# A change to a kernel

A Trainium2 kernel in raw Bass. Each change is traced through the code before it is run; then its result is given, and at the end why.

## The inputs

The reference program's inputs, by name, type and shape:

~~~text
x: float32 [64, 32, 256]
cond_2048: float32 [64, 256]
L0_cond_W_ih: float32 [256, 768]
L0_cond_W_hh: float32 [256, 768]
L0_cond_b_ih: float32 [768]
L0_cond_b_hh: float32 [768]
L0_attn_Wq: float32 [2048, 256]
L0_attn_Wk: float32 [2048, 256]
L0_attn_Wv: float32 [2048, 256]
L0_attn_Wo: float32 [256, 2048]
L0_attn_gq: float32 [128]
L0_attn_gk: float32 [128]
L0_cond2_b: float32 [256]
L0_ffn_w_gate: float32 [1024, 256]
L0_ffn_w_up: float32 [1024, 256]
L0_ffn_w_down: float32 [256, 1024]
L0_ffn_ln_weight: float32 [1024]
L1_cond_W_emb: float32 [256, 512]
L1_cond_b_emb: float32 [512]
L1_cond_g_norm: float32 [256]
L1_cond_W_qkv: float32 [256, 768]
L1_cond_g_q: float32 [16]
L1_cond_g_k: float32 [16]
L1_cond_W_out: float32 [256, 256]
L1_attn_gamma: float32 [256]
L1_attn_Wq: float32 [256, 2048]
L1_attn_Wkv: float32 [256, 256]
L1_attn_Wo: float32 [2048, 256]
L1_ffn_w_fc: float32 [1024, 256]
L1_ffn_w_proj: float32 [256, 1024]
~~~

## The kernel

This version passes the check below. Parts that the changes do not touch are left out, as marked.

~~~python
from contextlib import ExitStack
import numpy as np
import concourse.bass as bass
from concourse import mybir
F32 = mybir.dt.float32
BF16 = mybir.dt.bfloat16
I32 = mybir.dt.int32
ALU = mybir.AluOpType
ACT = mybir.ActivationFunctionType
AX = mybir.AxisListType
P = 128
B, T, D = 64, 32, 256
KD = D // P
H, HD = 16, 128
CD = 16
F = 1024
KF = F // P
GB = P // T
NA = 8
BA = B // NA
TA = BA * T
GA = TA // P
# ... lines 23 to 32 stand in the diff
SHRINKS = np.linspace(0.4, 1.0, 16)
NS = len(SHRINKS)
PIECES = 8
PC = NBLK * BLK // PIECES
PB = NBLK // PIECES
GROUPS = (range(0, 6), range(6, 11), range(11, 16))
BY_DVE = (2, 1, 1)
# ... lines 40 to 45 left out
class Tally:
    def __init__(self, sem, per_trip):
        self.sem, self.per_trip, self.n = sem, per_trip, 0
    def raised_by(self, ins):
        self.n += 1
        ins.then_inc(self.sem, 1)
        return ins
    def at(self, trip, n):
        return trip * self.per_trip + n
    def end_trip(self):
        assert self.n == self.per_trip, (self.sem, self.n, self.per_trip)
        self.n = 0
def layers(nc, io, out):
    with ExitStack() as ctx:
        def sb(name, shape, dt=F32):
            return ctx.enter_context(nc.sbuf_tensor(name, shape, dt))
        def sem(name):
            return ctx.enter_context(nc.semaphore(name))
        def tally(name, per_trip):
            return Tally(sem(name), per_trip)
        ident = sb("ident", [P, P])
        ident_bf = sb("ident_bf", [P, P], BF16)
        ones = sb("ones", [P, P])
        minus_half = sb("minus_half", [P, P])
# ... lines 70 to 74 left out
        cols = sb("cols", [P, 18])
        kmask = sb("kmask", [P, 10])
        w_big = sb("w_big", [P, 4, KD * H * HD])
        gru_mem = sb("gru_mem", [P, 2 * H * TA])
        work = sb("work", [P, 13312])
        probs_t = sb("probs_t", [P, H, P])
        x_res = sb("x_res", [P, 2 * GA, D])
        x_in_buf, x1 = x_res[:, 0:GA, :], x_res[:, GA:2 * GA, :]
# ... lines 83 to 93 left out
        stats = sb("stats", [P, 448])
        psum = ctx.enter_context(nc.psum_tensor("psum", [P, 8, 512], F32))
        def bank(b):
            return psum[:, b, :]
# ... lines 98 to 103 left out
        GK0, B0, BE0, GN0, GM0, WM0 = 0, 2, 4, 8, 10, 12
# ... lines 105 to 137 left out
        def per_block(ap):
# ... lines 139 to 153 stand in the diff
        y_t = work[:, 11264:11776].rearrange("p (k n) -> p k n", k=KD)
        y_tok = work[:, 11776:12288].rearrange("p (g n) -> p g n", g=GA)
# ... lines 156 to 183 left out
        c_p = work[:, 6656:7168]
        c_o = work[:, 7168:7424].rearrange("p (k n) -> p k n", k=KD)
# ... lines 186 to 191 stand in the diff
        l_bn = stats[:, 272:272 + 6 * GA].rearrange("p (g n) -> p g n", g=GA)
        l_mean, l_var, l_d, l_ms, l_r, l_b = (stats[:, 288 + GA * j:288 + GA * (j + 1)] for j in range(6))
# ... lines 194 to 215 left out
        const_on = tally("const_on", 0)
        raw_sum_on, raw_sum_all, prep_step = tally("raw_sum_on", 0), tally("raw_sum_all", 0), tally("prep_step", 0)
# ... lines 218 to 224 left out
        w5_out, w5_again = sem("w5_out"), sem("w5_again")
        film_sum = tally("film_sum", 0)
        h_on, h_kept, rz_sum, cand_sum, rz_on, cand_on, cand_in, carry_on = \
# ... lines 228 to 239 stand in the diff
                ("wo_sum", GA), ("x1_on", GA), ("x1_turned", 1), ("xt_on", 1), ("conv_on", 2 * T), ("y_turned", 1),
# ... lines 241 to 245 left out
        pads_on, w_out_on = tally("pads_on", 0), tally("w_out_on", 0)
# ... lines 247 to 266 left out
        def rows_of(c):
            return first_rows if isinstance(c, int) and c == 0 else x_c
        def ffn1(c):
# ... lines 270 to 277 stand in the diff
            return 5 - g
# ... lines 279 to 385 left out
        def _(pe):
# ... lines 387 to 444 left out
            def emb():
                pe.wait_ge(emb_in, 16)
                for m in range(4):
                    for k in range(KD):
                        mm = pe.matmul(bank(6)[:, m * B:(m + 1) * B], w_emb[:, (k * 4 + m) * P:(k * 4 + m + 1) * P],
# ... lines 450 to 486 stand in the diff
                pe.wait_ge(v_in, 16 * unit + 16)
                for n in range(PAIRS):
                    g, half = n // 2, n % 2
                    if n >= 2:
                        pe.wait_ge(ot_on.sem, unit * PAIRS + n - 1)
# ... lines 492 to 495 left out
                    mm.then_inc(pv_sum.sem, 1)
            def gate_up(c, n):
                g, half = n // 2, n % 2
                for j, w in ((0, gate_q), (1, up_q)):
                    if n:
                        pe.wait_ge((sil_on, hid_on)[j].sem, 2 * GA * c + n)
                    for k in range(KD):
                        mm = pe.matmul(bank(6 + j), yq_t[:, k, g * P:(g + 1) * P], w[:, k, half * 512:(half + 1) * 512],
                                       start=(k == 0), stop=(k == KD - 1))
                    mm.then_inc(gu_sum.sem, 1)
# ... lines 506 to 521 left out
            def turn_x1(c):
                pe.wait_ge(x1_on.sem, GA * c + GA)
                for k in range(KD):
                    for g in range(GA):
                        mm = pe.transpose(bank(7)[:, k * TA + g * P:k * TA + (g + 1) * P],
                                          x1[:, g, k * P:(k + 1) * P], ident[:])
                mm.then_inc(x1_turned.sem, 1)
# ... lines 529 to 541 left out
                mm.then_inc(yq_turned.sem, 1)
# ... lines 543 to 604 stand in the diff
                    qk_tiles(i + 1, 0, (5,))
                if ffn:
# ... lines 607 to 623 stand in the diff
                    pe.wait_ge(proj_kept.sem, UNITS * TILES)
# ... lines 625 to 628 left out
                    down_turn(c, 1)
# ... lines 630 to 643 stand in the diff
            chunk(NA - 1, True, True, False)
# ... lines 645 to 877 left out
            pe.wait_ge(x2_on.sem, NA * GA)
# ... lines 879 to 885 left out
        @block.scalar
# ... lines 887 to 893 stand in the diff
                    t = 4 * quad + step
                    act.wait_ge(rz_sum.sem, t + 1)
                    act.activation(gates, rz(u)[:, :, s, :], ACT.Tanh, scale=0.5).then_inc(rz_on.sem, 1)
# ... lines 897 to 922 left out
            def keep_values(pair, half):
                for n in (2 * half, 2 * half + 1):
                    act.wait_ge(v_sum.sem, V_TILES * pair + n + 1)
                    if not (isinstance(pair, int) and pair == 0 and half == 0):
                        act.wait_ge(v_out[n % 2], 32 * (2 * pair + half))
                    act.activation(v_stage[:, n % 2, :], bank(4 + n), ACT.Copy).then_inc(v_kept.sem, 1)
# ... lines 929 to 952 left out
            def squares(quad, g):
                part = w5_tmp[:, g, BY_DVE[g]:len(GROUPS[g]), :]
                act.wait_ge(rest_pool.sem, quad * REST + REST_END[g])
                act.activation(part, part, ACT.Square).then_inc(sq_act.sem, 1)
# ... lines 957 to 963 left out
            act.wait_ge(rest_dve.sem, 3 * PIECES)
            act.activation(w5_tmp[:, 2, 0:5, :], w5_tmp[:, 2, 0:5, :], ACT.Square).then_inc(sq_act.sem, 1)
            act.wait_ge(const_in, 16 * 6)
# ... lines 967 to 998 stand in the diff
            def keep_outputs(unit, u, tiles):
                for n in tiles:
                    g, half = n // 2, n % 2
                    act.wait_ge(pv_sum.sem, unit * PAIRS + n + 1)
                    h0 = u * HU + half * HT
                    act.activation(o_t[:, h0:h0 + HT, g * P:(g + 1) * P],
                                   bank(4 + n % 2).rearrange("p (h n) -> p h n", h=HT), ACT.Copy).then_inc(ot_on.sem, 1)
            def silu(c, n):
                act.wait_ge(gu_sum.sem, 4 * GA * c + 2 * n + 1)
                if n:
                    act.wait_ge(hid_on.sem, 2 * GA * c + n)
                g = n // 2
                act.activation(sil, bank(6), ACT.Silu, scale=gate_a[:, g:g + 1]).then_inc(sil_on.sem, 1)
# ... lines 1012 to 1016 left out
            def keep_hidden(c, g):
# ... lines 1018 to 1020 left out
                act.activation(hq_t.rearrange("p f n -> p (f n)"), bank_bf(6), ACT.Copy).then_inc(hqt_on.sem, 1)
            def keep_x1(c):
                act.wait_ge(x1_turned.sem, c + 1)
                act.activation(x_t.rearrange("p k n -> p (k n)"), bank(7), ACT.Copy).then_inc(xt_on.sem, 1)
            def keep_y(c):
                act.wait_ge(y_turned.sem, c + 1)
                act.activation(y_tok.rearrange("p g n -> p (g n)"), bank(6), ACT.Copy).then_inc(ytok_on.sem, 1)
            def keep_yq(c):
                act.wait_ge(yq_turned.sem, c + 1)
                act.activation(yq_t.rearrange("p k n -> p (k n)"), bank_bf(7)[:, 0:KD * TA], ACT.Copy)\
# ... lines 1031 to 1037 stand in the diff
                for dst, src in ((w_qkv, "W_qkv"), (w_kv, "W_kv"), (wq1, "Wq1"), (wo1, "Wo1")):
                    act.dma_start(dst, io[src]).then_inc(wb_in, 16)
# ... lines 1040 to 1071 stand in the diff
                        raw_sum_on.raised_by(act.activation(dst.rearrange("p a b -> p (a b)"), raw[j], ACT.Abs,
                                                            accum_out=abs_sums[:, j:j + 1]))
                    act.wait_ge(w5_out, 16 * len(W5_PARTS))
# ... lines 1075 to 1109 stand in the diff
                    silu(c, 2)
# ... lines 1111 to 1116 left out
            def keep_w5(tiles):
                for n in tiles:
                    act.wait_ge(w5_turned.sem, n + 1)
                    src = bank(2 + n % 2).rearrange("p (j n) -> p j n", j=4)
                    if n < 4:
                        dst = fc_t[:, :, 2 * n * P:(2 * n + 2) * P].rearrange("p k (o n) -> p o k n", o=2)
                        src = src.rearrange("p (o k) n -> p o k n", o=2)
                    else:
                        o, f0 = (n - 4) // 2, 4 * (n % 2)
                        dst = proj_t[:, f0:f0 + 4, o * P:(o + 1) * P]
# ... lines 1127 to 1207 left out
            def chunk1(i, cond, rot, ffn, prep, late):
# ... lines 1209 to 1255 left out
                    apply_norm(ci)
# ... lines 1257 to 1271 stand in the diff
            with act.Fori(0, NA - 3) as last:
# ... lines 1273 to 1275 left out
            act.wait_ge(pads_on.sem, 2)
# ... lines 1277 to 1313 left out
        def _(pool):
            const_on.raised_by(pool.memset(ones[:], 1.0))
# ... lines 1316 to 1321 stand in the diff
                    pool.tensor_copy(hc[:, k, :].rearrange("p (b t) -> p b t", t=T),
# ... lines 1323 to 1360 left out
            def times_scale(quad):
                piece = last_piece if isinstance(quad, int) and quad == PIECES - 1 else w5[:, bass.ds(quad * PC, PC)]
                pool.wait_ge(out_step.sem, out_step.at(quad + 1, 0))
                pool.tensor_tensor(blocks(piece), blocks(piece), per_block(scale5), ALU.mult).then_inc(w5_on.sem, 1)
            def squared(quad, g):
                part = w5_tmp[:, g, 0:BY_DVE[g], :]
                pool.wait_ge(rest_dve.sem, 3 * quad + g + 1)
                pool.tensor_tensor(part, part, part, ALU.mult).then_inc(sq_pool.sem, 1)
            recurrence(0, True, False)
# ... lines 1370 to 1395 stand in the diff
                    row_rms(0)
                    hidden_rms(i - 1, 1)
            def row_rms(c):
                pool.wait_ge(xs_on.sem, GA * c + GA)
                pool.tensor_tensor(x_ms, x_ms, rms_eps[:], ALU.add).then_inc(xms_on.sem, 1)
                pool.wait_ge(xms_on.sem, c + 1)
                pool.tensor_tensor(x_rms, x_ms, minus_half[:, 0:GA], ALU.pow).then_inc(xr_on.sem, 1)
# ... lines 1403 to 1446 left out
        def _(dve):
            def link(ins, step=prep_step, trip=0, fill=None):
                step.raised_by(ins)
                if fill is not None:
                    next(fill, None)
                dve.wait_ge(step.sem, step.at(trip, step.n))
# ... lines 1453 to 1468 left out
            def rsqrt(link_up, y, x, tmp):
                link_up(dve.tensor_scalar(tmp.bitcast(I32), x.bitcast(I32), 1, None, ALU.logical_shift_right))
                link_up(dve.tensor_scalar(y.bitcast(I32), tmp.bitcast(I32), -1.0, float(0x5f3759df), ALU.mult, ALU.add))
                for _ in range(3):
                    link_up(dve.tensor_tensor(tmp, y, y, ALU.mult))
                    link_up(dve.scalar_tensor_tensor(tmp, tmp, -0.5, x, ALU.mult, ALU.mult))
                    link_up(dve.scalar_tensor_tensor(y, tmp, 1.5, y, ALU.add, ALU.mult))
            def per_row(ap, n):
                return ap.unsqueeze(2).broadcast_to([ap.shape[0], ap.shape[1], n])
# ... lines 1478 to 1572 left out
            def films():
                dve.wait_ge(film_sum.sem, 1)
                for m in range(4):
                    src = bank(6)[:, m * B:(m + 1) * B]
                    if m < KD:
                        link(dve.tensor_scalar(film[:, 0, m, :], src, cols[:, BE0 + m:BE0 + m + 1], 1.0, ALU.add, ALU.add))
                        dve.tensor_scalar(film[:, 0, m, :], film[:, 0, m, :], cols[:, GN0 + m:GN0 + m + 1], None, ALU.mult)
                    else:
                        dve.tensor_scalar(film[:, 1, m - KD, :], src, cols[:, BE0 + m:BE0 + m + 1], None, ALU.add)
            link(dve.tensor_scalar(cols[:, GK0:GK0 + 1], cols[:, GK0:GK0 + 1], cols[:, GK0 + 1:GK0 + 2], HD ** -0.5,
                                   ALU.mult, ALU.mult))
            link(dve.tensor_scalar(kmask[:, 0:HU], kmask[:, 0:HU], kmask[:, 8:9], kmask[:, 9:10], ALU.mult, ALU.mult))
            link(dve.tensor_scalar(kmask[:, 0:HU], kmask[:, 0:HU], CD ** -0.5, None, ALU.mult))
            def ternary():
                dve.wait_ge(raw_sum_all.sem, 1)
                link(dve.tensor_scalar(cols[:, WM0:WM0 + 3], bank(7)[:, 0:3], 1.0 / (F * D), 1e-5, ALU.mult, ALU.max))
                link(dve.reciprocal(cols[:, WM0 + 3:WM0 + 6], cols[:, WM0:WM0 + 3]))
                for j, dst in enumerate((gate_q, up_q, down_q)):
# ... lines 1591 to 1626 stand in the diff
                ulink(dve.tensor_reduce(row_sum, att, AX.X, ALU.add))
# ... lines 1628 to 1641 stand in the diff
                flink(dve.tensor_scalar(y_max, y_max, 1e-5, None, ALU.max))
# ... lines 1643 to 1651 left out
            def hidden(c, g, halves):
                for half in halves:
                    n = 2 * g + half
                    dve.wait_ge(gu_sum.sem, 4 * GA * c + 2 * n + 2)
                    dve.wait_ge(sil_on.sem, 2 * GA * c + n + 1)
                    if g and half == 0:
                        dve.wait_ge(hss_on.sem, GA * c + g)
                        dve.wait_ge(hidw_on.sem, GA * c + g)
                    dve.scalar_tensor_tensor(hid[:, half * 512:(half + 1) * 512], bank(7), up_a[:, g:g + 1], sil,
                                             ALU.mult, ALU.mult).then_inc(hid_on.sem, 1)
# ... lines 1662 to 1680 left out
            def add_ffn(c, g):
                dve.wait_ge(down_sum.sem, GA * c + g + 1)
# ... lines 1683 to 1717 stand in the diff
                if ffn:
                    dve.wait_ge(x_in, 16 * c + 16)
                    if tail:
# ... lines 1721 to 1746 stand in the diff
                if not more:
# ... lines 1748 to 1849 left out
            def chunk1(i, cond, rot, ffn, prep, late):
# ... lines 1851 to 1903 left out
                if ffn and not cond:
                    dve.wait_ge(y_out, 16 * ni + 16)
                    dve.wait_ge(pj_sum.sem, ni + 1)
                    dve.tensor_tensor(y_buf.rearrange("p g n -> p (g n)"), bank(6),
                                      ffn1(ni)[0].rearrange("p g n -> p (g n)"), ALU.add).then_inc(y_on.sem, 1)
                if rot and cond:
                    if ffn:
                        dve.wait_ge(res_on.sem, ni + 1)
# ... lines 1912 to 1920 stand in the diff
            chunk(1, False, True, True)
            with dve.Fori(0, NA - 3) as last:
# ... lines 1923 to 1930 left out
            def conv1(lags):
                conv(NA - 1, lags, x_t, y_t, xt_on, 1, conv_on, cols[:, B0:B0 + KD])
# ... lines 1933 to 1975 left out
    scale = np.float32(HD ** -0.5)
# ... lines 1977 to 2035 left out
~~~

## The check

Each version is built for the chip and then run in the instruction-level simulator with its race detector on. The run must end, and the outputs must be finite and agree with the reference within bounds. A version can fail by a data race, a semaphore race, a deadlock, NaN or inf, wrong values, a read of memory that it has not written, or a refusal by the build. The simulator fills memory that was never written with NaN and refuses most reads of bytes that still belong to an earlier tile.

## Change 1, to the kernel above

~~~diff
--- before.py
+++ after.py
@@ -23,10 +23,11 @@
 HU = H // 2
 UNITS = 2 * NA
 HT = 4
-QK_TILES = GA * 2 * HU // HT
+QK_TILES = HU
 V_TILES = H * HD // 512
 TILES = QK_TILES
 PAIRS = GA * HU // HT
+HP = HU // PAIRS
 BLK = 64
 NBLK = 2 * F * D // BLK // P
 QMAX = 15
@@ -139,15 +140,16 @@
             return ap.unsqueeze(2).broadcast_to([P, PB, BLK])
         hc = work[:, 0:512].rearrange("p (k n) -> p k n", k=KD)
         v_stage = w_emb[:, 0:2 * 512].rearrange("p (s n) -> p s n", s=2)
-        qk_raw = work[:, 512:4608].rearrange("p (g s n) -> p g s n", g=GA, s=2)
+        qk_t = work[:, 512:4608].rearrange("p (s h n) -> p s h n", s=2, h=HU)
         v_tok = work[:, 4608:6656].rearrange("p (g n) -> p g n", g=GA)
-        qk_t = work[:, 6656:8704].rearrange("p (u s h n) -> p u s h n", u=2, s=2, h=HT)
-        sq = work[:, 8704:9728].rearrange("p (u n) -> p u n", u=2)
-        att = work[:, 10240:10752].rearrange("p (e j) -> p e j", j=T)
+        sq = work[:, 6656:8704].rearrange("p (u n) -> p u n", u=4)
+        att = work[:, 8704:9216].rearrange("p (e j) -> p e j", j=T)
+        head_ss = work[:, 9216:9216 + TA]
+        p_rows = work[:, 9728:10240]
+        att_t = work[:, 10240:10752].rearrange("p (e i) -> p e i", i=T)
         o_t = gru_mem[:, 0:H * TA].rearrange("p (h n) -> p h n", h=H)
         qk_ms = stats[:, 0:32]
         qk_r = stats[:, 32:64]
-        qk_tmp = stats[:, 128:160]
         row_max = stats[:, 64:80]
         row_sum = stats[:, 80:96]
         x_t = work[:, 10752:11264].rearrange("p (k n) -> p k n", k=KD)
@@ -186,6 +188,8 @@
         c_att = work[:, 7680:8704].rearrange("p (g e j) -> p g e j", g=GA, j=T)
         x_ms, x_rms = stats[:, 0:GA], stats[:, 4:4 + GA]
         rms_eps = sb("rms_eps", [P, GA])
+        head_eps = sb("head_eps", [P, 1])
+        picks = sb("picks", [P, 32 + PAIRS - 1])
         NC = GA * 2 * H
         c_ms, c_r, c_tmp = (stats[:, 8 + NC * j:8 + NC * (j + 1)] for j in range(3))
         c_max, c_sum, r_max, r_sum = (stats[:, 208 + 16 * j:224 + 16 * j] for j in range(4))
@@ -228,12 +232,13 @@
             (tally(n, k) for n, k in (("h_on", 1), ("h_kept", 1), ("rz_sum", 1), ("cand_sum", 1), ("rz_on", 1),
                                       ("cand_on", 1), ("cand_in", 2), ("carry_on", 3)))
         hc_on = tally("hc_on", KD)
-        proj_sum, proj_kept, sq_on, ss_on, kn_on, turned, t_on, s_sum, s_on, z_on, e_on, p_on, \
+        proj_sum, proj_kept, pick_sum, ss_kept, ss_turned, ms_on, r_on, s_sum, s_on, at_on, z_on, e_on, pt_on, p_on, \
             pv_sum, ot_on = \
             (tally(n, k) for n, k in (
-                ("proj_sum", TILES), ("proj_kept", TILES), ("sq_on", QK_TILES), ("ss_on", QK_TILES), ("kn_on", GA), ("turned", PAIRS), ("t_on", PAIRS), ("s_sum", PAIRS), ("s_on", PAIRS),
-                ("z_on", 1), ("e_on", 1), ("p_on", 1), ("pv_sum", PAIRS), ("ot_on", PAIRS)))
-        soft_step, norm_step = tally("soft_step", 6), tally("norm_step", 12)
+                ("proj_sum", TILES), ("proj_kept", TILES), ("pick_sum", PAIRS), ("ss_kept", 1), ("ss_turned", 1),
+                ("ms_on", 1), ("r_on", 1), ("s_sum", PAIRS), ("s_on", PAIRS), ("at_on", 1),
+                ("z_on", 1), ("e_on", 1), ("pt_on", 1), ("p_on", 1), ("pv_sum", PAIRS), ("ot_on", PAIRS)))
+        soft_step = tally("soft_step", 7)
         wo_sum, x1_on, x1_turned, xt_on, conv_on, y_turned, ytok_on, yq_on, yq_turned, yqt_on, gu_sum, sil_on, hid_on, \
             hss_on, hidw_on, hms_on, hr_on, hq_on, hq_turned, hqt_on, down_sum, x2_on, ffn_step = \
             (tally(n, k) for n, k in (
@@ -270,8 +275,8 @@
             if isinstance(c, int) and c == NA - 1:
                 return x_c, *(work[:, j * 512:(j + 1) * 512].rearrange("p (k n) -> p k n", k=KD) for j in range(2))
             return x3_buf, x3_t, y3_t
-        def wo_bank(c):
-            return 0 if isinstance(c, int) and c == NA - 1 else 6
+        def wo_out(c, g):
+            return bank(g)[:, 0:D] if isinstance(c, int) and c == NA - 1 else bank(3)[:, g * D:(g + 1) * D]
         def c_bank(c):
             return 0 if isinstance(c, int) and c == 0 else 6
         def cs_bank(g):
@@ -450,37 +455,45 @@
                                        taps[:, k, :], start=(k == 0), stop=(k == KD - 1))
                 film_sum.raised_by(mm)
             pe.wait_ge(const_in, 16 * 6)
-            def tile(j, index, parity, g, h0):
-                if not (isinstance(index, int) and index < 2):
-                    pe.wait_ge(proj_kept.sem, index - 1)
-                for k in range(KD):
-                    at = k * H * HD + h0 * HD
-                    mm = pe.matmul(bank(parity), hc[:, k, g * P:(g + 1) * P], w_big[:, j, at:at + HT * HD],
-                                   start=(k == 0), stop=(k == KD - 1))
-                mm.then_inc(proj_sum.sem, 1)
             def qk_tiles(i, u, tiles):
                 for n in tiles:
-                    g, j, half = n // 4, n // 2 % 2, n % 2
-                    tile(j, (2 * i + u) * TILES + n, n % 2, g, u * HU + half * HT)
-            def turn(unit, n, first):
-                g, half = n // 2, n % 2
-                pe.wait_ge(kn_on.sem, unit * GA + g + 1)
-                if not (first and n == 0):
-                    pe.wait_ge(t_on.sem, unit * PAIRS + n)
+                    index, s, pair = (2 * i + u) * TILES + n, n % 2, n // 2
+                    if not (isinstance(index, int) and index < 2):
+                        pe.wait_ge(proj_kept.sem, index - 1)
+                    for o in range(HP):
+                        at = (u * HU + pair * HP + o) * HD
+                        for k in range(KD):
+                            mm = pe.matmul(bank(n % 2)[:, o * TA:(o + 1) * TA],
+                                           w_big[:, s, k * H * HD + at:k * H * HD + at + HD], hc[:, k, :],
+                                           start=(k == 0), stop=(k == KD - 1))
+                    mm.then_inc(proj_sum.sem, 1)
+            def square_sums(unit, pair):
+                pe.wait_ge(proj_kept.sem, unit * TILES + 2 * pair + 2)
+                if pair == 0 and not (isinstance(unit, int) and unit == 0):
+                    pe.wait_ge(ms_on.sem, unit)
                 for s in range(2):
-                    for h in range(HT):
-                        at = (half * HT + h) * HD
-                        mm = pe.transpose(bank(2 + s)[:, h * P:(h + 1) * P], qk_raw[:, g, s, at:at + HD], ident[:])
-                mm.then_inc(turned.sem, 1)
+                    for o in range(HP):
+                        r = slice((2 * s + o) * T, (2 * s + o + 1) * T)
+                        mm = pe.matmul(bank(2)[r, 0:TA], picks[:, PAIRS - 1 - pair:PAIRS - 1 - pair + T],
+                                       sq[:, pair % 2 * 2 + s, o * TA:(o + 1) * TA],
+                                       start=(pair == 0), stop=(pair == PAIRS - 1))
+                mm.then_inc(pick_sum.sem, 1)
+            def turn_squares(unit):
+                pe.wait_ge(ss_kept.sem, unit + 1)
+                for g in range(GA):
+                    mm = pe.transpose(bank(2)[:, TA + g * P:TA + (g + 1) * P], head_ss[:, g * P:(g + 1) * P], ident[:])
+                mm.then_inc(ss_turned.sem, 1)
             def scores(unit, n, first):
-                pe.wait_ge(t_on.sem, unit * PAIRS + n + 1)
+                pe.wait_ge(proj_kept.sem, unit * TILES + 2 * n + 2)
                 if n >= 2:
                     pe.wait_ge(s_on.sem, unit * PAIRS + n - 1)
                 elif not first:
                     pe.wait_ge(ot_on.sem, unit * PAIRS - 1 + n)
-                for h in range(HT):
-                    mm = pe.matmul(bank(4 + n % 2)[:, h * P:(h + 1) * P], qk_t[:, n % 2, 0, h, :],
-                                   qk_t[:, n % 2, 1, h, :], start=True, stop=True)
+                for o in range(HP):
+                    for g in range(GA):
+                        tok = slice(g * P, (g + 1) * P)
+                        mm = pe.matmul(bank(4 + n % 2)[:, (o * GA + g) * P:(o * GA + g + 1) * P],
+                                       qk_t[:, 1, n * HP + o, tok], qk_t[:, 0, n * HP + o, tok], start=True, stop=True)
                 mm.then_inc(s_sum.sem, 1)
             def outputs(unit):
                 pe.wait_ge(p_on.sem, unit + 1)
@@ -543,62 +556,68 @@
             def residual(c, groups):
                 for g in groups:
                     for h in range(H):
-                        mm = pe.matmul(bank(wo_bank(c) + g)[:, 0:D], o_t[:, h, g * P:(g + 1) * P],
+                        mm = pe.matmul(wo_out(c, g), o_t[:, h, g * P:(g + 1) * P],
                                        w_big[:, 3, h * D:(h + 1) * D], start=(h == 0), stop=(h == H - 1))
                     mm.then_inc(wo_sum.sem, 1)
             def chunk(i, tail, ffn, more):
                 c = i - 1
                 first = isinstance(i, int) and i == 0
-                turn(2 * i, 0, first)
+                scores(2 * i, 0, first)
                 qk_tiles(i, 1, (0,))
-                scores(2 * i, 0, first)
+                turn_squares(2 * i)
                 if tail:
                     gate_up(c - 1, 2)
+                scores(2 * i, 1, first)
                 qk_tiles(i, 1, (1,))
-                turn(2 * i, 1, first)
-                qk_tiles(i, 1, (2,))
-                scores(2 * i, 1, first)
+                scores(2 * i, 2, first)
                 if tail:
                     gate_up(c - 1, 3)
-                qk_tiles(i, 1, (3,))
-                turn(2 * i, 2, first)
+                qk_tiles(i, 1, (2,))
+                square_sums(2 * i + 1, 0)
+                scores(2 * i, 3, first)
                 if tail:
                     down_turn(c - 1, 0)
-                qk_tiles(i, 1, (4,))
-                scores(2 * i, 2, first)
+                qk_tiles(i, 1, (3,))
                 if tail:
                     down(c - 1, 0)
-                qk_tiles(i, 1, (5,))
-                turn(2 * i, 3, first)
-                qk_tiles(i, 1, (6,))
-                scores(2 * i, 3, first)
-                if tail:
                     down_turn(c - 1, 1)
-                qk_tiles(i, 1, (7,))
+                if ffn:
+                    pe.wait_ge(ot_on.sem, PAIRS * 2 * i)
+                    if tail:
+                        pe.wait_ge(x1_on.sem, GA * c)
+                    residual(c, (0,))
                 if tail:
                     down(c - 1, 1)
                 if ffn:
-                    pe.wait_ge(ot_on.sem, PAIRS * 2 * i)
-                    if tail:
-                        pe.wait_ge(x2_on.sem, GA * c)
-                    residual(c, range(GA))
+                    residual(c, (1,))
+                qk_tiles(i, 1, (4,))
+                square_sums(2 * i + 1, 1)
+                qk_tiles(i, 1, (5,))
+                if ffn:
+                    turn_x1(c)
+                qk_tiles(i, 1, (6,))
+                square_sums(2 * i + 1, 2)
+                qk_tiles(i, 1, (7,))
                 outputs(2 * i)
+                square_sums(2 * i + 1, 3)
                 if first:
                     pe.wait_ge(raw_sum_on.sem, 3)
                     pe.wait_ge(v_kept.sem, V_TILES * T // 2)
                     raw_sum_all.raised_by(pe.matmul(bank(7)[:, 0:3], ones[:], abs_sums, start=True, stop=True))
                     emb()
-                if ffn:
-                    turn_x1(c)
                 for n in range(PAIRS):
-                    turn(2 * i + 1, n, False)
+                    scores(2 * i + 1, n, False)
                     if more:
                         if n == 0:
                             pe.wait_ge(hc_on.sem, KD * i + 2 * KD)
                         qk_tiles(i + 1, 0, (n,))
-                    scores(2 * i + 1, n, False)
+                    if n == 0:
+                        turn_squares(2 * i + 1)
+                    if more and n == 2:
+                        square_sums(2 * i + 2, 0)
                 if more:
                     qk_tiles(i + 1, 0, (4,))
+                    square_sums(2 * i + 2, 1)
                 if ffn:
                     turn_y(c)
                 if more:
@@ -607,17 +626,19 @@
                     turn_yq(c)
                 if more:
                     qk_tiles(i + 1, 0, (6,))
+                    square_sums(2 * i + 2, 2)
+                    qk_tiles(i + 1, 0, (7,))
                 if ffn:
                     pe.wait_ge(yqt_on.sem, c + 1)
                     gate_up(c, 0)
-                if more:
-                    qk_tiles(i + 1, 0, (7,))
-                elif ffn:
+                if not more:
                     gate_up(c, 1)
                 outputs(2 * i + 1)
-                if ffn and more:
-                    gate_up(c, 1)
-                if not more:
+                if more:
+                    square_sums(2 * i + 2, 3)
+                    if ffn:
+                        gate_up(c, 1)
+                else:
                     gate_up(c, 2)
                     gate_up(c, 3)
                     pe.wait_ge(ot_on.sem, PAIRS * UNITS)
@@ -630,14 +651,18 @@
                     down(c, 1)
             pe.wait_ge(wqk_in, 16 * 2)
             pe.wait_ge(hc_on.sem, KD)
-            qk_tiles(0, 0, range(QK_TILES))
-            for half in range(2):
-                value_tiles(T // 2 - 1, half)
+            pe.wait_ge(const_on.sem, 8)
+            for n in range(QK_TILES):
+                qk_tiles(0, 0, (n,))
+                if n % 2 == 0 and n:
+                    square_sums(0, n // 2 - 1)
+            value_tiles(T // 2 - 1, 0)
+            square_sums(0, 3)
+            value_tiles(T // 2 - 1, 1)
             pe.wait_ge(v_kept.sem, V_TILES * T // 2 - 2)
             pe.wait_ge(wo_in, 16)
             chunk(0, False, False, True)
             pe.wait_ge(ternary_on.sem, 3)
-            pe.wait_ge(const_on.sem, 5)
             chunk(1, False, True, True)
             with pe.Fori(0, NA - 3) as last:
                 chunk(last + 2, True, True, True)
@@ -887,7 +912,7 @@
         def _(act):
             for dst, src in ((w_hh, "W_hh"), (taps, "condT")):
                 act.dma_start(dst, io[src]).then_inc(gru_in, 16)
-            act.wait_ge(const_on.sem, 4)
+            act.wait_ge(const_on.sem, 7)
             def recurrence(quad, first, last):
                 for step in range(4):
                     u, s = step // 2, step % 2
@@ -967,32 +992,53 @@
             act.activation(mask_bf[:], mask, ACT.Copy)
             const_on.raised_by(act.activation(ident_bf[:], ident[:], ACT.Copy))
             keep_values(T // 2 - 2, 1)
-            def keep_tile(dst, index, parity):
-                act.wait_ge(proj_sum.sem, index + 1)
-                act.activation(dst, bank(parity), ACT.Copy).then_inc(proj_kept.sem, 1)
-            def keep_qk(unit, first, tiles):
+            def keep_qk(unit, tiles):
                 for n in tiles:
-                    g, j, half = n // 4, n // 2 % 2, n % 2
-                    if not first:
-                        act.wait_ge(turned.sem, unit * PAIRS - PAIRS + 2 * g + half + 1)
-                    if first and n in (0, 3):
-                        act.wait_ge(w5_out, 16 * (n // 3 + 1))
-                    keep_tile(qk_raw[:, g, j, half * 512:(half + 1) * 512], unit * TILES + n, n % 2)
+                    index, s, pair = unit * TILES + n, n % 2, n // 2
+                    act.wait_ge(proj_sum.sem, index + 1)
+                    if isinstance(unit, int) and unit == 0:
+                        if n < 2:
+                            act.wait_ge(w5_out, 16 * (n + 1))
+                    else:
+                        act.wait_ge(s_sum.sem, unit * PAIRS - PAIRS + pair + 1)
+                    dst = qk_t[:, s, pair * HP:(pair + 1) * HP, :].rearrange("p h n -> p (h n)")
+                    if s:
+                        act.activation(dst, bank(n % 2), ACT.Copy, scale=cols[:, GK0:GK0 + 1])
+                    else:
+                        act.activation(dst, bank(n % 2), ACT.Copy)
+                    if not (isinstance(unit, int) and unit == 0 and pair < 2):
+                        act.wait_ge(pick_sum.sem, unit * PAIRS + pair - 1)
+                    act.activation(sq[:, pair % 2 * 2 + s, :], bank(n % 2), ACT.Square).then_inc(proj_kept.sem, 1)
+            def keep_sums(unit):
+                act.wait_ge(pick_sum.sem, unit * PAIRS + PAIRS)
+                act.activation(head_ss, bank(2)[:, 0:TA], ACT.Identity, bias=head_eps[:]).then_inc(ss_kept.sem, 1)
+            def keep_means(unit):
+                act.wait_ge(ss_turned.sem, unit + 1)
+                if not (isinstance(unit, int) and unit == 0):
+                    act.wait_ge(r_on.sem, unit)
+                act.activation(qk_ms.rearrange("p (n h o) -> p n o h", n=2 * GA, o=HP),
+                               bank(2)[:, TA:2 * TA].rearrange("p (n o x) -> p n o x", n=2 * GA, o=HP)[:, :, :, 0:PAIRS],
+                               ACT.Copy).then_inc(ms_on.sem, 1)
             def take_scores(unit, n):
                 act.wait_ge(s_sum.sem, unit * PAIRS + n + 1)
                 if not (isinstance(unit, int) and unit == 0) and n == 0:
-                    act.wait_ge(p_on.sem, unit)
+                    act.wait_ge(at_on.sem, unit)
+                by_group = att_t.rearrange("p (g h) i -> p h g i", g=GA)
                 for b in range(GB):
                     q = slice(b * T, (b + 1) * T)
-                    src = bank(4 + n % 2)[q, :].rearrange("p (h j) -> p h j", h=HT)[:, :, b * T:(b + 1) * T]
-                    ins = act.activation(att[q, n * HT:(n + 1) * HT, :], src, ACT.Copy)
+                    src = bank(4 + n % 2)[q, :].rearrange("p (o g i) -> p o g i", o=HP, g=GA)[:, :, :, b * T:(b + 1) * T]
+                    ins = act.activation(by_group[q, n * HP:(n + 1) * HP], src, ACT.Copy)
                 ins.then_inc(s_on.sem, 1)
-            def keep_turned(unit, n):
-                act.wait_ge(turned.sem, unit * PAIRS + n + 1)
-                if n >= 2:
-                    act.wait_ge(s_sum.sem, unit * PAIRS + n - 1)
-                act.activation(qk_t[:, n % 2, 0], bank(2), ACT.Copy)
-                act.activation(qk_t[:, n % 2, 1], bank(3), ACT.Copy, scale=cols[:, GK0:GK0 + 1]).then_inc(t_on.sem, 1)
+            def spread_probs(unit):
+                act.wait_ge(pt_on.sem, unit + 1)
+                if isinstance(unit, int) and unit == 0:
+                    act.wait_ge(pads_on.sem, 1)
+                else:
+                    act.wait_ge(pv_sum.sem, unit * PAIRS)
+                for b in range(GB):
+                    rows = slice(b * T, (b + 1) * T)
+                    ins = act.activation(probs_t[rows, :, rows], p_rows[rows, :].rearrange("p (e i) -> p e i", i=T), ACT.Copy)
+                ins.then_inc(p_on.sem, 1)
             def exps(unit):
                 act.wait_ge(z_on.sem, unit + 1)
                 act.activation(att, att, ACT.Exp).then_inc(e_on.sem, 1)
@@ -1031,7 +1077,7 @@
                     .then_inc(yqt_on.sem, 1)
             def load_layer1():
                 act.wait_ge(proj_sum.sem, UNITS * TILES)
-                act.wait_ge(ss_on.sem, UNITS * QK_TILES)
+                act.wait_ge(ss_turned.sem, UNITS)
                 act.wait_ge(x2_out, 16)
                 act.dma_start(first_rows, out[:, 0:GA, :]).then_inc(xc_in, 16)
                 act.dma_start(w_out, io["W_out"]).then_inc(w_out_in, 16)
@@ -1040,32 +1086,30 @@
             def chunk(i, tail, ffn, more):
                 c = i - 1
                 first = isinstance(i, int) and i == 0
-                keep_turned(2 * i, 0)
-                keep_qk(2 * i + 1, False, (0,))
                 take_scores(2 * i, 0)
+                keep_qk(2 * i + 1, (0,))
+                keep_means(2 * i)
                 if tail:
                     silu(c - 1, 2)
-                keep_qk(2 * i + 1, False, (1,))
-                keep_turned(2 * i, 1)
-                keep_qk(2 * i + 1, False, (2,))
                 take_scores(2 * i, 1)
+                keep_qk(2 * i + 1, (1,))
+                take_scores(2 * i, 2)
                 if tail:
                     silu(c - 1, 3)
-                keep_qk(2 * i + 1, False, (3,))
-                keep_turned(2 * i, 2)
+                keep_qk(2 * i + 1, (2,))
+                take_scores(2 * i, 3)
                 if tail:
                     hidden_squares(c - 1, 1)
                     keep_hidden(c - 1, 0)
-                keep_qk(2 * i + 1, False, (4,))
-                take_scores(2 * i, 2)
-                keep_qk(2 * i + 1, False, (5,))
-                keep_turned(2 * i, 3)
-                keep_qk(2 * i + 1, False, (6,))
-                take_scores(2 * i, 3)
+                keep_qk(2 * i + 1, (3,))
                 if tail:
                     keep_hidden(c - 1, 1)
-                keep_qk(2 * i + 1, False, (7,))
                 exps(2 * i)
+                spread_probs(2 * i)
+                keep_qk(2 * i + 1, (4, 5))
+                if ffn:
+                    keep_x1(c)
+                keep_qk(2 * i + 1, (6, 7))
                 if first:
                     act.wait_ge(raw_in, 16 * 3)
                     for j, dst in enumerate((gate_q, up_q, down_q)):
@@ -1075,35 +1119,36 @@
                 else:
                     act.wait_ge(wo_sum.sem, GA * i)
                 keep_outputs(2 * i, 0, range(PAIRS))
-                if ffn:
-                    keep_x1(c)
+                keep_sums(2 * i + 1)
                 for n in range(PAIRS):
-                    keep_turned(2 * i + 1, n)
+                    take_scores(2 * i + 1, n)
                     if more:
-                        keep_qk(2 * i + 2, False, (n,))
-                    take_scores(2 * i + 1, n)
+                        keep_qk(2 * i + 2, (n,))
+                    if n == 0:
+                        keep_means(2 * i + 1)
                 if not more:
                     load_layer1()
                 if more:
-                    keep_qk(2 * i + 2, False, (4,))
+                    keep_qk(2 * i + 2, (4,))
                 if ffn:
                     keep_y(c)
                 if more:
-                    keep_qk(2 * i + 2, False, (5,))
+                    keep_qk(2 * i + 2, (5,))
                 exps(2 * i + 1)
                 if ffn:
                     keep_yq(c)
                 if more:
-                    keep_qk(2 * i + 2, False, (6,))
+                    keep_qk(2 * i + 2, (6, 7))
+                spread_probs(2 * i + 1)
                 if ffn:
                     silu(c, 0)
-                if more:
-                    keep_qk(2 * i + 2, False, (7,))
-                else:
+                if not more:
                     silu(c, 1)
                 keep_outputs(2 * i + 1, 1, range(PAIRS))
-                if ffn and more:
-                    silu(c, 1)
+                if more:
+                    keep_sums(2 * i + 2)
+                    if ffn:
+                        silu(c, 1)
                 if ffn:
                     hidden_squares(c, 0)
                 if not more:
@@ -1257,15 +1302,10 @@
                 if ffn and cond:
                     keep_residual(ni)
             act.wait_ge(shr_err.sem, 3 * PIECES - 1)
-            for n in range(QK_TILES):
-                keep_qk(0, True, (n,))
-                if n >= 2:
-                    act.wait_ge(ss_on.sem, n - 1)
-                act.wait_ge(proj_kept.sem, n + 1)
-                part = qk_raw[:, n // 4, n // 2 % 2, n % 2 * 512:(n % 2 + 1) * 512]
-                act.activation(sq[:, n % 2, :], part, ACT.Square).then_inc(sq_on.sem, 1)
-            for half in range(2):
-                keep_values(T // 2 - 1, half)
+            keep_qk(0, range(QK_TILES))
+            keep_values(T // 2 - 1, 0)
+            keep_sums(0)
+            keep_values(T // 2 - 1, 1)
             act.wait_ge(shr_err.sem, 3 * PIECES)
             chunk(0, False, False, True)
             chunk(1, False, True, True)
@@ -1316,6 +1356,10 @@
             const_on.raised_by(pool.memset(minus_half[:], -0.5))
             const_on.raised_by(pool.memset(magic_col[:], MAGIC))
             const_on.raised_by(pool.memset(rms_eps[:], 1e-6))
+            const_on.raised_by(pool.memset(head_eps[:], 1e-5))
+            const_on.raised_by(pool.memset(picks[:], 0.0))
+            pool.wait_ge(const_on.sem, 6)
+            const_on.raised_by(pool.memset(picks[:, PAIRS - 1:PAIRS], 1.0 / HD))
             pool.memset(h_pad, 0.0).then_inc(h_kept.sem, 1)
             def chunk_in(i):
                 for k in range(KD):
@@ -1370,26 +1414,22 @@
             with pool.Fori(0, T // 4 - 2) as before:
                 recurrence(before + 1, False, False)
             recurrence(T // 4 - 1, False, True)
-            def squares(unit, tiles):
-                for n in tiles:
-                    g, j, half = n // 4, n // 2 % 2, n % 2
-                    pool.wait_ge(proj_kept.sem, unit * TILES + n + 1)
-                    if not (isinstance(unit, int) and unit == 0 and n < 2):
-                        pool.wait_ge(ss_on.sem, unit * QK_TILES + n - 1)
-                    part = qk_raw[:, g, j, half * 512:(half + 1) * 512]
-                    pool.tensor_tensor(sq[:, n % 2, :], part, part, ALU.mult).then_inc(sq_on.sem, 1)
+            def head_rms(unit):
+                pool.wait_ge(ms_on.sem, unit + 1)
+                if not (isinstance(unit, int) and unit == 0):
+                    pool.wait_ge(z_on.sem, unit)
+                pool.tensor_tensor(qk_r, qk_ms, minus_half[:, 0:2 * GA * HU], ALU.pow).then_inc(r_on.sem, 1)
             def hidden_rms(c, g):
                 pool.wait_ge(hms_on.sem, GA * c + g + 1)
                 pool.tensor_tensor(h_r, h_ms, minus_half[:, 0:1], ALU.pow).then_inc(hr_on.sem, 1)
             def chunk(i, tail, ffn, more):
-                squares(2 * i + 1, range(0, 4))
+                head_rms(2 * i)
                 if tail:
                     hidden_rms(i - 2, 1)
-                squares(2 * i + 1, range(4, QK_TILES))
                 if more:
                     pool.wait_ge(proj_sum.sem, (2 * i + 2) * TILES)
                     chunk_in(i + 1)
-                    squares(2 * i + 2, range(QK_TILES))
+                head_rms(2 * i + 1)
                 if ffn:
                     hidden_rms(i - 1, 0)
                 if not more:
@@ -1591,36 +1631,22 @@
                     link(dve.tensor_scalar(raw[j], raw[j], cols[:, WM0 + 3 + j:WM0 + 4 + j], MAGIC, ALU.mult, ALU.add))
                     link(dve.tensor_scalar(raw[j], raw[j], MAGIC, 1.0, ALU.subtract, ALU.min))
                     ternary_on.raised_by(dve.tensor_scalar(dst.rearrange("p a b -> p (a b)"), raw[j], -1.0, None, ALU.max))
-            def sums(unit, tiles):
-                for n in tiles:
-                    g, j, half = n // 4, n // 2 % 2, n % 2
-                    dve.wait_ge(sq_on.sem, unit * QK_TILES + n + 1)
-                    at = (2 * g + j) * HU + half * HT
-                    dve.tensor_reduce(qk_ms[:, at:at + HT], sq[:, n % 2, :].rearrange("p (h d) -> p h d", d=HD),
-                                      AX.X, ALU.add).then_inc(ss_on.sem, 1)
-            def inverse_rms(unit):
-                def nlink(ins):
-                    link(ins, norm_step, unit)
-                dve.wait_ge(ss_on.sem, unit * QK_TILES + QK_TILES)
-                nlink(dve.tensor_scalar(qk_ms, qk_ms, 1.0 / HD, 1e-5, ALU.mult, ALU.add))
-                rsqrt(nlink, qk_r, qk_ms, qk_tmp)
-                norm_step.end_trip()
-            def normalise_k(unit):
-                for g in range(GA):
-                    part = qk_raw[:, g, 1, :].rearrange("p (h d) -> p h d", d=HD)
-                    at = (2 * g + 1) * HU
-                    dve.tensor_tensor(part, part, per_row(qk_r[:, at:at + HU], HD), ALU.mult).then_inc(kn_on.sem, 1)
             def soft_in(unit):
                 def ulink(ins):
                     link(ins, soft_step, unit)
                 dve.wait_ge(s_on.sem, unit * PAIRS + PAIRS)
-                by_group = att.rearrange("p (g h) j -> p g h j", g=GA)
-                q_r = qk_r.rearrange("p (g s h) -> p g s h", g=GA, s=2)[:, :, 0, :]
-                ulink(dve.tensor_tensor(by_group, by_group, q_r.unsqueeze(3).broadcast_to([P, GA, HU, T]), ALU.mult))
+                dve.wait_ge(r_on.sem, unit + 1)
+                q_r, k_r = (qk_r.rearrange("p (g s h) -> p g s h", g=GA, s=2)[:, :, s, :].unsqueeze(3)
+                            .broadcast_to([P, GA, HU, T]) for s in range(2))
+                by_group, by_group_t = (ap.rearrange("p (g h) j -> p g h j", g=GA) for ap in (att, att_t))
+                ulink(dve.tensor_tensor(by_group_t, by_group_t, k_r, ALU.mult))
+                dve.transpose(att.rearrange("p e j -> p (e j)"), att_t.rearrange("p e i -> p (e i)")).then_inc(at_on.sem, 1)
+                dve.wait_ge(at_on.sem, unit + 1)
+                ulink(dve.tensor_tensor(by_group, by_group, q_r, ALU.mult))
                 ulink(dve.tensor_tensor(att, att, mask.unsqueeze(1).broadcast_to([P, H, T]), ALU.add))
                 ulink(dve.tensor_reduce(row_max, att, AX.X, ALU.max))
                 dve.tensor_tensor(att, att, per_row(row_max, T), ALU.subtract).then_inc(z_on.sem, 1)
-            def soft_out(unit, first):
+            def soft_out(unit):
                 def ulink(ins):
                     link(ins, soft_step, unit)
                 dve.wait_ge(e_on.sem, unit + 1)
@@ -1628,14 +1654,9 @@
                 ulink(dve.reciprocal(row_sum, row_sum))
                 ulink(dve.tensor_tensor(att, att, per_row(row_sum, T), ALU.mult))
                 soft_step.end_trip()
-                if first:
-                    dve.wait_ge(pads_on.sem, 1)
-                else:
-                    dve.wait_ge(pv_sum.sem, unit * PAIRS)
-                for b in range(GB):
-                    q = slice(b * T, (b + 1) * T)
-                    ins = dve.transpose(probs_t[q, :, b * T:(b + 1) * T], att[q])
-                ins.then_inc(p_on.sem, 1)
+                if not (isinstance(unit, int) and unit == 0):
+                    dve.wait_ge(p_on.sem, unit)
+                dve.transpose(p_rows, att.rearrange("p e j -> p (e j)")).then_inc(pt_on.sem, 1)
             def quantise_y(c, flink):
                 dve.wait_ge(ytok_on.sem, c + 1)
                 flink(dve.tensor_reduce(y_max, y_tok, AX.X, ALU.max, apply_absolute_value=True))
@@ -1683,35 +1704,24 @@
                 dve.scalar_tensor_tensor(x1[:, g, :], bank(7)[:, 0:D], h_as[g], x1[:, g, :], ALU.mult, ALU.add)\
                     .then_inc(x2_on.sem, 1)
             def add_attention(c, g):
-                dve.wait_ge(wo_sum.sem, GA * c + g + 1)
-                dve.tensor_tensor(x1[:, g, :], bank(wo_bank(c) + g)[:, 0:D], x_in_buf[:, g, :], ALU.add).then_inc(x1_on.sem, 1)
+                dve.wait_ge(wo_sum.sem, GA * c + GA)
+                dve.tensor_tensor(x1[:, g, :], wo_out(c, g), x_in_buf[:, g, :], ALU.add).then_inc(x1_on.sem, 1)
             def chunk(i, tail, ffn, more):
                 c = i - 1
                 first = isinstance(i, int) and i == 0
                 def flink(ins):
                     link(ins, ffn_step, c)
-                def conv1(lags):
-                    if ffn:
-                        conv(c, lags, x_t, y_t, xt_on, 1, conv_on, cols[:, B0:B0 + KD])
                 if tail:
-                    hidden(c - 1, 1, (0,))
-                sums(2 * i + 1, (0, 1))
-                if tail:
-                    hidden(c - 1, 1, (1,))
+                    hidden(c - 1, 1, (0, 1))
                     weigh(c - 1, 1)
-                sums(2 * i + 1, (2, 3))
-                if tail:
                     quantise_hidden(c - 1, 1, lambda ins: link(ins, hid_step, c - 1))
                     hid_step.end_trip()
-                    add_ffn(c - 1, 0)
-                sums(2 * i + 1, (4, 5))
                 soft_in(2 * i)
                 if tail:
+                    add_ffn(c - 1, 0)
+                soft_out(2 * i)
+                if tail:
                     add_ffn(c - 1, 1)
-                sums(2 * i + 1, (6, 7))
-                inverse_rms(2 * i + 1)
-                soft_out(2 * i, first)
-                normalise_k(2 * i + 1)
                 if first:
                     ternary()
                     films()
@@ -1721,26 +1731,13 @@
                         dve.wait_ge(x2_out, 16 * c)
                     for g in range(GA):
                         add_attention(c, g)
-                conv1(range(0, 10))
-                if more:
-                    sums(2 * i + 2, (0, 1))
-                conv1(range(10, T))
+                    conv(c, range(T), x_t, y_t, xt_on, 1, conv_on, cols[:, B0:B0 + KD])
                 soft_in(2 * i + 1)
                 if ffn:
                     quantise_y(c, flink)
-                if more:
-                    sums(2 * i + 2, (2, 3))
-                soft_out(2 * i + 1, False)
-                if more:
-                    sums(2 * i + 2, (4, 5))
+                soft_out(2 * i + 1)
                 if ffn:
-                    hidden(c, 0, (0,))
-                if more:
-                    sums(2 * i + 2, (6, 7))
-                    inverse_rms(2 * i + 2)
-                    normalise_k(2 * i + 2)
-                if ffn:
-                    hidden(c, 0, (1,))
+                    hidden(c, 0, (0, 1))
                     weigh(c, 0)
                     quantise_hidden(c, 0, flink)
                     ffn_step.end_trip()
@@ -1912,9 +1909,6 @@
                     add_attention1(i)
                 if rot:
                     r_step.end_trip()
-            sums(0, range(QK_TILES))
-            inverse_rms(0)
-            normalise_k(0)
             errors(PIECES - 1, 2)
             piece_out(PIECES - 1)
             chunk(0, False, False, True)
~~~

### Trace

1. Hunks in order.
 - Constants: QK_TILES = HU = 8, HP = HU // PAIRS = 2 (GA = 2, PAIRS = 4).
 - `work` views: `qk_t` 512:4608, `sq` 6656:8704, `att` 8704:9216, `head_ss` 9216:9472, `p_rows` 9728:10240, `att_t` 10240:10752.
 - New tensors `head_eps` and `picks` [P, 35].
 - Tallies: pick_sum, ss_kept, ss_turned, ms_on, r_on, at_on and pt_on added; sq_on, ss_on, kn_on, turned, t_on and norm_step dropped; soft_step 7.
 - `wo_out`: bank 3 halves, or banks 0/1 for the last chunk.
 - PE: transposed projections, `square_sums` and `turn_squares` in bank 2, new chunk order, wait const_on 8.
 - ACT: `keep_qk` with the `cols` scale, `keep_sums`, `keep_means`, `spread_probs`, new order.
 - Pool: constants and `head_rms`.
 - DVE: two block transposes in the softmax, new chunk order, and the preamble loses `sums`, `inverse_rms` and `normalise_k`.

2. Constants. Pool raises const_on for ones, minus_half, magic_col, rms_eps, head_eps and picks: 6. `pool.wait_ge(const_on.sem, 6)` precedes the column write, number 7. ACT waits for 7 before its `ident_bf` copy, number 8, so no other increment can stand in for the first six. PE waits for 8, and ACT reaches number 8 before any qk tile is needed.

3. Picks arithmetic. For pair p the slice starts at 3-p and column 3 holds 1/HD, so row p of each 32-row strip receives the mean square. Strips 0, 32, 64 and 96 are (2s+o)*32. `start=(pair == 0)` applies per strip; the Trainium skill's PSUM page says first_mm clears bits per bank and written quadrant, so strips do not disturb each other. `turn_squares(2i)` writes bank 2 columns 256:512 before `square_sums(2i+1, 0)`, and `turn_squares(2i+1)` at n == 0 comes before `square_sums(2i+2, 0)` at n == 2. No group is open when the transposes clear bits.

4. Bank 2 readers. `keep_sums` waits for all four pick_sum; `turn_squares` waits ss_kept; `keep_means` waits ss_turned; the next pair 0 waits `ms_on.sem, unit`. Columns after the turn are ((g*2+s)*2+o)*32+x; `keep_means` takes n = (g s), o, x 0:4 into n*8+h*2+o, which is the (g s h) order of `qk_r`. The mapping holds.

5. `sq` slots. Pair 2 of unit 0 waits pick_sum 1; pair 0 of unit 1 waits 3, which is unit 0 through pair 2, the last reader of those slots. For unit 15, pair 3 waits 62, which covers pair 1 of that unit. WAR is closed by `act.wait_ge(pick_sum.sem, unit * PAIRS + pair - 1)`.

6. Scores. `lhsT` is k and `rhs` is q, so rows are keys; `by_group` puts head and group at (g h). `k_r` scales rows, the 32x32 block transpose swaps key and query within each strip, then `q_r` scales rows. Links: 4 in `soft_in` and 3 in `soft_out`, 7 in all. `att_t` reuse is held by at_on, `p_rows` by `dve.wait_ge(p_on.sem, unit)`, `probs_t` by pv_sum.

7. Deadlock, steady chunk, i = 2. PE reaches qk 3 needing only tile 1 kept. ACT's `keep_hidden(c-1, 1)` needs PE's second `down_turn`, issued before the residual. Exps need DVE `soft_in`, which needs r_on from Pool, which needs ms_on from the early `keep_means`. PE's `turn_x1` needs `add_attention`, which comes after `add_ffn(c-1, 1)`; `down(c-1, 1)` is issued before it. Tiles 4 and 5 are projected before `turn_x1` and kept by ACT before `keep_x1`. Tiles 6 and 7 follow on both sides. In the second half, `hidden(c, 0, (0, 1))` needs `gate_up(c, 1)`, issued after outputs whose probabilities `spread_probs` has already delivered. No cycle appears in the printed lines.

8. Bank 3. Both residual halves share it; `add_attention` now waits `GA * c + GA`, so DVE reads only after PE finishes, and the next residual waits `x1_on.sem, GA * c`. For c = 7 banks 0 and 1 are free after `proj_kept.sem, UNITS * TILES`.

9. Preamble memory. Old tile 0 (512:1024) waited w5_out 16, and tile 3 (2048) waited 32. New tile 0 lies at 512, tile 1 at 2560; waits 16 then 32 cover these no less. `sq` at 6656:8704 now starts before shr_err reaches 24. The definition of `w5_tmp` is left out, so which group lies there is not printed. Group 2 alone is still live after 23 errors, and the old writes of that stage were at 512:4608 and 8704:9728. Nothing printed shows an overlap.

10. New operand in the preamble: `act.activation(dst, bank(n % 2), ACT.Copy, scale=cols[:, GK0:GK0 + 1])`. Who writes `cols[:, GK0]`? DVE, in place, by `link(dve.tensor_scalar(cols[:, GK0:GK0 + 1], cols[:, GK0:GK0 + 1], cols[:, GK0 + 1:GK0 + 2], HD ** -0.5, ...`. It raises prep_step, and `link` makes only DVE wait on that. Formerly ACT first read this column in `keep_turned`, after turned, which needed kn_on, which DVE raised in `normalise_k(0)`, later in its program than the link. That chain is removed.

11. What orders the new read? Tile 1 of unit 0 on ACT follows: `const_in` 96 (the raw load only), shr_err 23, proj_sum 2 and w5_out 32. proj_sum rests on PE's wqk_in, hc_on and const_on 8. The w5_out parts rest on earlier pieces. Of the waits that rest on DVE, shr_err 23 is the latest. It is `errors(PIECES - 1, 0)` and `errors(PIECES - 1, 1)`, whose calls are left out. The printed body has the cols links after `films` is defined and before `ternary`; from there to `errors(PIECES - 1, 2)` the visible text consists of definitions. The two earlier error calls therefore most naturally stand ahead of the links, with the piece work. In that order, 23 is reached while the column may still hold the raw gain, and the ACT read and the DVE write are unordered.

12. Could chunk 0 repair this? `act.wait_ge(shr_err.sem, 3 * PIECES)` does come after the links in DVE order, but it follows `keep_qk(0, range(QK_TILES))`. All four k tiles of unit 0 have already used the scale. Later units are safe behind that wait.

13. Remaining places. `head_rms` waits ms_on and z_on; `load_layer1` waits ss_turned for all 16 units, and all scores have been taken by then. `keep_sums` rewrites `head_ss` only after `keep_means` waited ss_turned. `scores` relies on proj_kept on the Square, which follows the Copy on ACT, a strict FIFO in the Trainium skill's TensorE page.

14. Weighing. The arithmetic, slots and loop order hold. The one access without a visible ordering is ACT's read of `cols[:, GK0]` in the preamble against DVE's in-place product; the wait chain through kn_on went with `normalise_k`. The left-out position of the two error calls could still order it, so certainty is limited. The forecast is a data race, met first at tile 1 of unit 0.

Verdict before the run: it fails with a data race (chance of passing: 33 in 100).

### Result

The version failed with a data race.

~~~text
RaceCondition: Single-core race (core 0)
READ(cols) without proper synchronization with prior op WRITE(cols) which is DVE instruction #379, but this READ is only synchronized with DVE instructions through #378.
Prior Instruction I-7336 : DVE TensorScalarPtr wait:S[h_on]>=33 out=[dt.float32@cols_set:[[18, 128], [1, 1]]] in=[dt.float32@cols_set:[[18, 128], [1, 1]], dt.float32@cols_set+1:[[18, 128], [1, 1]], 0.08838834764831845] op0=AluOpType.mult reverse0=False op1=AluOpType.mult reverse1=False apply_transpose=False is_tensor_scalar_addr=False is_scalar_tensor_tensor=False is_tensor_tensor_scan=False negate_second_output=False  update:S[prep_step]++1
Current Instruction I-4800 : ACT Activation wait:S[w5_out]>=32 out=[dt.float32@work_set+2560:[[13312, 128], [1, 512]]] in=[dt.float32@psum_set+512:[[4096, 128], [1, 512]], 0, dt.float32@cols_set:[[18, 128], [1, 1]], 0] func=ActivationFunctionType.Copy 
~~~

## Trying a fix

Steps 10 and 11 of the trace found this fault. DVE #379 (I-7336) is the in-place product on `cols`; the ACT read I-4800, k tile 1 of unit 0, is ordered only through #378. A repair must signal #379 to ACT before `keep_qk(0, range(QK_TILES))`.

~~~diff
--- before.py
+++ after.py
@@ -229,4 +229,5 @@
         w5_out, w5_again = sem("w5_out"), sem("w5_again")
         film_sum = tally("film_sum", 0)
+        scale_on = tally("scale_on", 0)
         h_on, h_kept, rz_sum, cand_sum, rz_on, cand_on, cand_in, carry_on = \
             (tally(n, k) for n, k in (("h_on", 1), ("h_kept", 1), ("rz_sum", 1), ("cand_sum", 1), ("rz_on", 1),
@@ -1303,4 +1304,5 @@
                     keep_residual(ni)
             act.wait_ge(shr_err.sem, 3 * PIECES - 1)
+            act.wait_ge(scale_on.sem, 1)
             keep_qk(0, range(QK_TILES))
             keep_values(T // 2 - 1, 0)
@@ -1621,5 +1623,5 @@
                         dve.tensor_scalar(film[:, 1, m - KD, :], src, cols[:, BE0 + m:BE0 + m + 1], None, ALU.add)
             link(dve.tensor_scalar(cols[:, GK0:GK0 + 1], cols[:, GK0:GK0 + 1], cols[:, GK0 + 1:GK0 + 2], HD ** -0.5,
-                                   ALU.mult, ALU.mult))
+                                   ALU.mult, ALU.mult), scale_on)
             link(dve.tensor_scalar(kmask[:, 0:HU], kmask[:, 0:HU], kmask[:, 8:9], kmask[:, 9:10], ALU.mult, ALU.mult))
             link(dve.tensor_scalar(kmask[:, 0:HU], kmask[:, 0:HU], CD ** -0.5, None, ALU.mult))
~~~

The product raises `scale_on` to 1 on completion, and ACT waits for that before any tile of unit 0; `link` keeps DVE's own wait. #379 waits for `h_on` 33 and likely needs none of those tiles, so no cycle is expected. `prep_step` loses one increment, which matters only if a left-out line waits for a fixed count. One semaphore is added. The larger risk is a second fault behind this one, in preamble memory or banks. Chance of passing: 74 in 100.

The patched version failed with a data race.

~~~text
RaceCondition: Single-core race (core 0)
WRITE(ffn_mem) without proper synchronization with prior op READ(ffn_mem) which is Pool instruction #177, but this WRITE is only synchronized with Pool instructions through #176.
Prior Instruction I-6620 :  PL TensorTensor wait:S[out_step]>=70 out=[dt.float32@work_set+3072:[[13312, 128], [1, 512]]] in=[dt.float32@work_set+3072:[[13312, 128], [1, 512]], dt.float32@ffn_mem_set+2928:[[4096, 128], [1, 8], [0, 64]]] op=AluOpType.mult  update:S[w5_on]++1
Current Instruction I-7358 : DVE TensorTensor wait:S[out_step]>=76 out=[dt.float32@ffn_mem_set+2928:[[4096, 128], [1, 8]]] in=[dt.float32@ffn_mem_set+2912:[[4096, 128], [1, 8]], dt.float32@ffn_mem_set+2872:[[4096, 128], [1, 8]]] op=AluOpType.mult  update:S[out_step]++1
~~~

### A second try, on top of the first

The first fault is gone: the message no longer names `cols`; another that it hid shows. Pool #177 (I-6620), after `out_step` 70, is `times_scale(6)`: it reads `scale5` at ffn_mem 2928 and raises `w5_on`. DVE I-7358, after `out_step` 76, likely in `piece_out(PIECES - 1)`, rewrites those eight columns, ordered with Pool only through #176. The change removed `sums(0, range(QK_TILES))` before `errors(PIECES - 1, 2)`. Those sums waited for ACT's squares, ACT for PE's tiles, PE for Pool's `hc_on`, likely raised after #177. A repair must make DVE wait for pieces 0 to 6: `w5_on` at 7, one increment each. The wait belongs before `piece_out(PIECES - 1)`; restoring the sums would undo the change. The other printed preamble hand-overs keep their waits.

~~~diff
--- before.py
+++ after.py
@@ -1913,4 +1913,5 @@
                     r_step.end_trip()
             errors(PIECES - 1, 2)
+            dve.wait_ge(w5_on.sem, PIECES - 1)
             piece_out(PIECES - 1)
             chunk(0, False, False, True)
~~~

Increment 7 of `w5_on` comes from #177 itself, so its read of `scale5` ends before piece 7 rewrites it. Pool's increment 8 needs `out_step` 80, which follows the new wait, so it cannot stand in. #177's own wait is for `out_step` 70, already reached, so no cycle is expected. The count assumes that no left-out line raises `w5_on` too. Another order that rested on the removed sums may still surface in later chunks, which no run has reached. Chance of passing: 68 in 100.

The patched version passed the check.

The run confirms both waits together; the wait on `w5_on` was never run alone, and the patched version was not run on a chip. The patch cures both races. Both waits stand earlier than they must: tile 0 of unit 0 does not read the gain, yet ACT waits before it, and all of `piece_out(PIECES - 1)` waits, not only the rewrite of `scale5`. The second try's route through `hc_on` is a guess at left-out lines; `w5_out`, for which ACT waited at tiles 0 and 3, may have carried the order.

## Why change 1 failed

The deciding rule is in the Trainium skill's architecture page: engines run in parallel and are ordered only by semaphores. The page calls unsynced access to the same memory a real hazard, so a chip could scale k by the unmultiplied gain (not run).

In the kernel before the change the gain's reader was `keep_turned`. It waited on `turned`, PE's `turn` waited on `kn_on`, and DVE raised that in `normalise_k(0)`, after its own `prep_step` wait on the product.

The second fault falls under the same rule, for a write after a read: an engine may rewrite an operand that another engine reads only behind a wait, direct or through a chain of waits, that cannot be met before the read completes. DVE's waits on `sq_on` in `sums(0, range(QK_TILES))` had given that order for `scale5` indirectly.

The trace in hindsight. The forecast was right, and for the real cause of the first message. Steps 10 and 11 decided it: the lost `kn_on` chain, then the list of waits that tile 1 passes. Step 12 rightly found that the wait for 24 on `shr_err` comes after all four k tiles.

Step 7 is false in "PE reaches qk 3 needing only tile 1 kept": at i = 2 PE must also pass `ss_kept` 5 in `turn_squares(4)` and `s_on` 18 in `scores(4, 3)`, besides the `gate_up` waits. Its finding of no cycle is unharmed, and the patched version ran to the end.

Step 11 rested on left-out calls of `errors`; the first message settles that doubt, since ACT's waits stop just before the product. Step 9 also rested on the unseen `w5_tmp`.

The trace missed one question. Step 1 noted that DVE's preamble loses `sums`, `inverse_rms` and `normalise_k`, but no step asked which waits DVE lost with them, such as `sq_on` in `sums(0, range(QK_TILES))`. The run of the first try showed a second race from that loss, so the access in step 14's "The one access without a visible ordering" was not the only unordered one.

To carry over. When a change moves the read of an operand, such as a per-partition scale, earlier or deletes the step that used to come between it and a write on another engine, find the last writer of that operand and check that some wait before the new read is met only after that write completes. Then list the waits that the deleted step itself made, and check which later reads and writes relied on them.
